# A change to a kernel

A Trainium2 kernel in raw Bass. Each change is traced through the code before it is run; then its result is given, and at the end why.

## The inputs

From the reference program:

~~~python
kernel_name = 'mk_xattn_ffn_d4_seqx_r8_3eec24'
~~~

The reference program's inputs, by name, type and shape:

~~~text
x: float32 [4, 256, 256]
ctx_2048: float32 [4, 1601, 256]
mask_BxS2_bk0: bool [4, 1601]
L0_ffn_gate_w: float32 [32, 256]
L0_ffn_w_gate_proj: float32 [32, 96, 256]
L0_ffn_w_up_proj: float32 [32, 96, 256]
L0_ffn_w_down_proj: float32 [32, 256, 96]
L1_xattn_decay: float32 []
L1_xattn_W_in: float32 [256, 256]
L1_xattn_b_in: float32 [256]
L1_xattn_W_out: float32 [256, 256]
L1_xattn_b_out: float32 [256]
L1_xattn_gamma: float32 [256]
L1_xattn_beta: float32 [256]
L1_ffn_gate_w: float32 [8, 256]
L1_ffn_router_bias: float32 [8]
L1_ffn_W1: float32 [8, 256, 176]
L1_ffn_W3: float32 [8, 256, 176]
L1_ffn_W2: float32 [8, 176, 256]
L1_ffn_sw1: float32 [352, 256]
L1_ffn_sw3: float32 [352, 256]
L1_ffn_sw2: float32 [256, 352]
L2_xattn_wq: float32 [256, 2048]
L2_xattn_wk: float32 [256, 512]
L2_xattn_wv: float32 [256, 512]
L2_xattn_wo: float32 [2048, 256]
L2_xattn_wk_ctx: float32 [256, 512]
L2_xattn_wv_ctx: float32 [256, 512]
L2_xattn_q_norm_w: float32 [128]
L2_xattn_k_norm_w: float32 [128]
L2_ffn_Wr: float32 [256, 4]
L2_ffn_br: float32 [4]
L2_ffn_Wg: float32 [4, 256, 1024]
L2_ffn_Wu: float32 [4, 256, 1024]
L2_ffn_Wd: float32 [4, 1024, 256]
L3_xattn_Wq: float32 [256, 256]
L3_xattn_Wk: float32 [256, 256]
L3_xattn_Wv: float32 [256, 256]
L3_ffn_w_gate: float32 [1024, 256]
L3_ffn_w_up: float32 [1024, 256]
L3_ffn_w_down: float32 [256, 1024]
~~~

## The kernel

This version passes the check below. Parts that the changes do not touch are left out, as marked.

~~~python
from contextlib import ExitStack
import numpy as np
import concourse.bass as bass
from concourse import mybir
F32 = mybir.dt.float32
F32R = mybir.dt.float32r
BF16 = mybir.dt.bfloat16
F16 = mybir.dt.float16
I32 = mybir.dt.int32
U8 = mybir.dt.uint8
ACT = mybir.ActivationFunctionType
ALU = mybir.AluOpType
AX = mybir.AxisListType
P = 128
B, S, D = 4, 256, 256
DC = D // P
TB = S // P
NT = B * TB
NTOK = B * S
M = 1601
MC = -(-M // P)
# ... lines 22 to 24 left out
LN_EPS = 1e-5
# ... lines 26 to 28 left out
MOE = {"L0": (32, 96, 0), "L1": (8, 176, 352)}
E2, F2 = 4, 1024
TILES2 = NT + E2 - 1
S_PAD = 2112
QH, KH, HD = 16, 4, 128
REP = QH // KH
H3, D3 = 32, 8
HG = 4
NG = H3 // HG
# ... lines 38 to 44 left out
class Steps:
    def __init__(self, sem):
        self.sem, self.base, self.done, self.i, self.per = sem, 0, 0, None, 0
    def then(self, engine, instruction):
        instruction.then_inc(self.sem, 1)
        self.done += 1
        value = self.base + self.done
        engine.wait_ge(self.sem, value if self.i is None else self.i * self.per + value)
# ... lines 53 to 57 left out
def program(nc, t, out):
    with ExitStack() as stack:
        def sem(name):
            return stack.enter_context(nc.semaphore(name))
# ... lines 62 to 66 left out
        def bank(n, width=BANK, at=0):
            return psum[:, n * BANK + at:n * BANK + at + width]
        x = sb("x", [P, NT, D])
        xn = sb("xn", [P, NT, D])
        xT = sb("xT", [P, DC, NTOK])
        ident = sb("ident", [P, P])
        identb = sb("identb", [P, P], BF16)
        identh = sb("identh", [P, P], F16)
        half_power = sb("half_power", [P, 2 * HD])
        zerob = sb("zerob", [1, BANK], BF16)
        ones = sb("ones", [P, P])
        stats = sb("stats", [P, NT, 6])
        mv = sb("mv", [P, NT, 2])
        veps = sb("veps", [P, NT])
        rstd = sb("rstd", [P, NT])
# ... lines 82 to 96 left out
        x_upd = sem("x_upd")
        ln_veps, ln_rstd = sem("ln_veps"), sem("ln_rstd")
        xn_done = sem("xn_done")
        xT_ps = sem("xT_ps")
        xT_cp = sem("xT_cp")
        later_consts, s_pland = sem("later_consts"), sem("s_pland")
        s_in = nc.dram_tensor("s_in_dram", (TILES2 * P, D), F32, kind="Internal").ap()
        s_out = nc.dram_tensor("s_out_dram", (TILES2 * P, D), F32, kind="Internal").ap()
        dve_steps = Steps(sem("dve_steps"))
# ... lines 106 to 108 left out
        UPDATES = [NT, NT, NT, NT, 2 * B * KH * TB, NT, B * NG, NT]
        X_AT = [sum(UPDATES[:k]) for k in range(len(UPDATES) + 1)]
# ... lines 111 to 118 left out
        def norm_vector(v, at, src):
            k = at["k"]
            for n in range(NT):
                ins = v.bn_stats(stats[:, n, :], src[:, n, :])
            dve_steps.then(v, ins)
            for n in range(NT):
                ins = v.bn_aggr(mv[:, n, :], stats[:, n, :])
            dve_steps.then(v, ins)
            v.tensor_scalar(veps[:, :], mv[:, :, 1], LN_EPS, None, ALU.add).then_inc(ln_veps, 1)
            v.wait_ge(ln_rstd, k + 1)
            for n in range(NT):
                v.tensor_scalar(xn[:, n, :], src[:, n, :], mv[:, n, 0:1], rstd[:, n:n + 1],
                                ALU.subtract, ALU.mult).then_inc(xn_done, 1)
        def norm_pool(g, at):
            g.wait_ge(ln_veps, at["k"] + 1)
            g.tensor_tensor(rstd[:, :], veps[:, :], half_power[:, 0:NT], ALU.pow).then_inc(ln_rstd, 1)
        def norm_tensor(pe, at):
            for n in range(NT):
                pe.wait_ge(xn_done, NT * at["k"] + n + 1)
                for c in range(DC):
                    last_t = pe.transpose(bank(2 * c + n // 4, P, (n % 4) * P),
                                          xn[:, n, c * P:(c + 1) * P], ident[:, :])
                if n % 4 == 3:
                    last_t.then_inc(xT_ps, 1)
        def norm_scalar(act, at):
            for q in range(4):
                hf, c = q // 2, q % 2
                act.wait_ge(xT_ps, at["ps"] + hf + 1)
                act.activation(xT[:, c, hf * HALF:(hf + 1) * HALF], bank(2 * c + hf),
                               ACT.Copy).then_inc(xT_cp, 1)
# ... lines 149 to 310 left out
        BLOCKS = [("L0", 0), ("L0", 1), ("L1", 0), ("L1", 1)]
        RUN_A = (0, 1, 2, 3)
        STAGES = list(MOE)
        FIRST = [sum(moe_chunks(name) for name, _ in BLOCKS[:k]) for k in range(len(BLOCKS) + 1)]
# ... lines 315 to 433 left out
        def moe_pool(g, run):
            norm_root(g, NORMS[run[0]][-1], 0)
            first, end = FIRST[run[0]], FIRST[run[-1] + 1]
# ... lines 437 to 485 left out
        def moe_scalar(act, run):
# ... lines 487 to 493 left out
            first, end = FIRST[run[0]], FIRST[run[-1] + 1]
# ... lines 495 to 749 left out
        def turn_weights(pe, k):
            name, _ = BLOCKS[k]
# ... lines 752 to 768 left out
        def moe_tensor(pe, run):
# ... lines 770 to 809 left out
            def down(m):
                k, s = block_of(m), m % 2
                begin, end = m == FIRST[k], m == FIRST[k + 1] - 1
# ... lines 813 to 822 left out
            first, end = FIRST[run[0]], FIRST[run[-1] + 1]
# ... lines 824 to 910 left out
        NS = len(STEPS)
# ... lines 912 to 961 left out
        def need(engine, semaphore, count):
            if not (isinstance(count, int) and count <= 0):
                engine.wait_ge(semaphore, count)
# ... lines 965 to 971 left out
        def l2_turns(engine, turn, steps=None):
# ... lines 973 to 1014 left out
        def l2x_pool(g_):
            def sums(g, c):
# ... lines 1017 to 1023 left out
                first = l2_p[(c - 1) % 3] if j == 1 else l2_acc[k]
# ... lines 1025 to 1028 left out
            def turn(g, slot, n):
                for c in range(NS):
                    at, step = ahead(c, 1, g, n)
                    if g is None and c == SECOND_HALF_AT[1]:
                        norm_root(g_, ATTENTION_NORMS[1], 1)
                    if at is not None:
                        sums(at, step)
                    if n is None:
                        continue
                    if c == 2:
                        g_.wait_ge(l2_qmsd, n + 1)
                        g_.tensor_tensor(l2_qrs[:, :], l2_qms[:, :], half_power[:, 0:U], ALU.pow).then_inc(l2_qrsd, 1)
                    for place, q in enumerate(GROUPS):
                        if c == KSQ_AT[q] + 1:
                            nb = min(4, KC - 4 * q)
                            g_.wait_ge(l2_kmsd, n * KG + (place + 1))
                            g_.tensor_tensor(l2_krs[:, q, 0:nb], l2_kms[:, q, 0:nb], half_power[:, 0:nb], ALU.pow).then_inc(l2_krsd, 1)
                            g_.wait_ge(l2_krsd, n * KG + (place + 1))
                            g_.tensor_tensor(l2_kn[place % 2][:, 0:nb, :], l2_kraw[place % 2][:, 0:nb, :],
                                             l2_krs[:, q, 0:nb].unsqueeze(2).to_broadcast([P, nb, HD]), ALU.mult)\
                                .then_inc(l2_knd, 1)
            l2_turns(g_, turn)
        def l2x_scalar(act):
# ... lines 1052 to 1054 left out
            def exp(g, c):
# ... lines 1056 to 1058 left out
                last = c - 3 if c >= 3 else NS - 2 + c if c < 2 else NS - 3
# ... lines 1060 to 1062 left out
                src = bank(c % 3)[0:r, :]
# ... lines 1064 to 1069 left out
            def turn(g, slot, n):
                new = 1 - slot
                for c in range(NS):
                    if n is not None and c < TB:
# ... lines 1074 to 1076 left out
                        src = bank(shared_bank(n, "project", c))
# ... lines 1078 to 1081 left out
                    elif n is not None and c < NPROJ:
# ... lines 1083 to 1090 left out
                        act.activation(l2_vhi[new][0:r, j, :], kv[0:r, HD:2 * HD], ACT.Copy).then_inc(l2_kvc, 1)
# ... lines 1092 to 1119 left out
                    for k in range(TB):
                        if c == QT_AT[k]:
                            act.wait_ge(l2_qT, n * TB + (k + 1))
                            act.activation(l2_qThi[new][:, k, :], bank(7), ACT.Copy).then_inc(l2_qTh, 1)
            l2_turns(act, turn)
            products(TURNS - 1, 1)
        def l2x_vector(v):
            v.wait_ge(x_upd, X_AT[4])
# ... lines 1128 to 1150 left out
            def add_out(g, k, half):
# ... lines 1152 to 1160 left out
                ins.then_inc(x_upd, 1)
# ... lines 1162 to 1171 left out
            def prepare(c, slot, n):
# ... lines 1173 to 1178 left out
                if TB <= c < NPROJ:
# ... lines 1180 to 1182 left out
                    v.tensor_tensor(l2_vlo[slot][0:r, j, :], bank(shared_bank(n, "project", c), 2 * HD)[0:r, HD:2 * HD],
                                    l2_vhi[slot][0:r, j, :].bitcast(F32), ALU.subtract).then_inc(l2_vl, 1)
# ... lines 1185 to 1201 left out
                if c == 6:
                    v.wait_ge(l2_qrsd, n + 1)
                    v.tensor_tensor(l2_q[:, :, :, :].rearrange("p k r n -> p (k r) n"),
                                    l2_qb[:, :, :, :].rearrange("p k r n -> p (k r) n"),
                                    l2_qrs[:, :].unsqueeze(2).to_broadcast([P, U, HD]), ALU.mult).then_inc(l2_qnd, 1)
# ... lines 1207 to 1230 left out
            def turn(g, slot, n):
                for c in range(NS):
                    at, step = ahead(c, 1, g, n)
                    if at is not None:
                        rest(at, step)
                    if g is None and c == SECOND_HALF_AT[0]:
                        norm_stats(v, x_rows, 1)
                    if g is None and c == SECOND_HALF_AT[2]:
                        attention_rows(v, 1)
                    if n is not None:
                        prepare(c, 1 - slot, n)
                        if c == TOP_AT:
                            tops(n, 0)
                        if c == M_AT:
                            shifts(n, 1 - slot, 0)
                    if g is not None:
                        if c == 0:
                            tops(g, 1)
                        if c == M1_AT:
                            shifts(g, slot, 1)
                        for k, turns_ago in ((0, 0), (1, 1)):
                            if isinstance(g, int) and g < turns_ago:
                                continue
                            if c == SUM_AT[k]:
                                inverse(g - turns_ago, k)
                            for half in range(2):
                                if c == Y_AT[k][half]:
                                    add_out(g - turns_ago, k, half)
# ... lines 1259 to 1262 left out
        def l2x_tensor(pe):
            def scores(g, slot, c):
# ... lines 1265 to 1271 left out
                last = c - 3 if c >= 3 else NS - 2 + c if c < 2 else NS - 3
                need(pe, l2_e, (g * (2 * NS) + 2 * (last + 1)) if c >= 3 else g * (2 * NS) + 2 * (last - NS + 1))
                dst = bank(c % 3)[0:even, :]
                keys = slice(a, a + even)
# ... lines 1276 to 1295 left out
            def sums(g, k):
                pe.wait_ge(l2_accd, g * NS + (TILE_END[k] + 1))
                if k == 1:
                    pe.wait_ge(x_upd, g * (2 * TB) + (X_AT[4] + 2))
# ... lines 1300 to 1302 left out
            def output(g, k, half):
# ... lines 1304 to 1307 left out
                else:
                    pe.wait_ge(x_upd, (g * TB + k) * 2 + (X_AT[4] + 1))
# ... lines 1310 to 1315 left out
            def maxima(g, k):
                pe.wait_ge(l2_top, g * TB + (k + 1))
                pe.transpose(bank(7, P)[0:REP, :], l2_mx[:, k * REP:(k + 1) * REP], ident[:, :]).then_inc(l2_mT, 1)
# ... lines 1319 to 1331 left out
            def search(slot, n, k, h, q):
                i = SEARCH.index((k, h, q))
                a, z = piece_cols(k, q)
                pe.wait_ge(l2_kTh, n * KG + (GROUPS.index(q) + 1))
# ... lines 1336 to 1342 left out
            def project(c, slot, n):
# ... lines 1344 to 1346 left out
                if c < NPROJ:
                    bank_free("project", c, n)
                    dst = bank(shared_bank(n, "project", c))
# ... lines 1350 to 1384 left out
            def turn(g, slot, n):
                for c in range(NS):
# ... lines 1387 to 1401 left out
                    if g is not None:
# ... lines 1403 to 1408 left out
                        if c == M1_AT:
                            if later:
                                pe.wait_ge(x_upd, g * (2 * TB) + X_AT[4])
# ... lines 1412 to 1446 left out
        s_yg = sb("s_yg", [P, NT, D], F32, top)
# ... lines 1448 to 1455 left out
        s_pos = sb("s_pos", [P, NT], I32, top)
# ... lines 1457 to 1465 left out
        (s_guland, s_dland, s_routing, s_routed, s_exp, s_scat, s_hd, s_yd, s_yland, s_got, ff_xTp, ff_xTd, ff_gu, ff_gd, ff_hTp,
         ff_hTd, ff_dn) = (sem(n) for n in (
# ... lines 1468 to 1479 left out
        def top_sync(sp):
# ... lines 1481 to 1487 left out
            sp.wait_ge(x_upd, X_AT[5])
            sp.dma_start(s_rw[:, :, :], t["L2_router"]).then_inc(s_pland, 16)
            sp.dma_start(s_rb[:, :], t["L2_rbias"].to_broadcast([P, E2])).then_inc(s_pland, 16)
            for e in range(E2):
                sp.dma_start(s_wd[:, e, :, :], t["L2_down"][:, e, :, :]).then_inc(s_dland, 16)
            sp.wait_ge(s_scat, 16 * NT)
            for n, (a, z) in enumerate(SX):
                sp.dma_start(s_xs[:, a:z, :], s_in[a * P:z * P, :].rearrange("(i p) d -> p i d", p=P)).then_inc(s_xland[n], 16)
            for i in range(TILES2):
                if i == TILES2 - 1:
                    first_sync(sp)
                sp.wait_ge(s_yd, i + 1)
                sp.dma_start(s_out[i * P:(i + 1) * P, :], s_xs[:, i, :]).then_inc(s_yland, 16)
        def top_pool(g):
            g.wait_ge(s_routed, 3)
            g.wait_ge(s_pland, 64)
            for n in range(NT):
                g.indirect_dma_start(s_in[:, :], bass.IndirectOffsetOnAxis(s_pos[:, n:n + 1], 0), xn[:, n, :], None)\
# ... lines 1506 to 1515 stand in the diff
            act.activation(s_a[:, :, :], s_log[:, :, :], ACT.Exp).then_inc(s_exp, 1)
            act.preload_act_table(ACT.Silu)
            def gate(i):
                for a in range(2):
                    act.wait_ge(ff_gu, 2 * i + a + 1)
                    act.activation(s_g[i % 2][:, a * HF:(a + 1) * HF], bank(a), ACT.Silu).then_inc(ff_gd, 1)
            gate(0)
            for i in range(TILES2):
                if i + 1 < TILES2:
                    gate(i + 1)
                need(act, ff_dn, i - 1)
# ... lines 1527 to 1530 left out
        def top_vector(v):
            v.wait_ge(x_upd, X_AT[5])
# ... lines 1533 to 1542 left out
            v.tensor_tensor(s_log[:, :, :], s_log[:, :, :], wide(s_max[:, :]), ALU.subtract).then_inc(s_routed, 1)
# ... lines 1544 to 1568 left out
            v.tensor_copy(s_pos[:, :], s_posf[:, :]).then_inc(s_routed, 1)
# ... lines 1570 to 1573 left out
            def turned(i):
                v.wait_ge(ff_xTp, i + 1)
                v.tensor_copy(s_xT[:, :, i * P:(i + 1) * P], bank(7, D).rearrange("p (c m) -> p c m", c=DC))\
                    .then_inc(ff_xTd, 1)
            def product(i):
                need(v, ff_hTp, 2 * (i - 1))
# ... lines 1580 to 1582 left out
                    v.tensor_tensor(s_h[i % 2][:, cols], bank(2 + a), s_g[i % 2][:, cols], ALU.mult).then_inc(s_hd, 1)
            turned(0)
            turned(1)
            product(0)
            for i in range(TILES2):
                if i + 1 < TILES2:
                    product(i + 1)
                if i + 2 < TILES2:
# ... lines 1591 to 1599 stand in the diff
            norm_tensor(pe, ln_top)
            pe.wait_ge(xT_cp, ln_top["cp_end"])
            pe.wait_ge(s_pland, 64)
            for n in range(NT):
                for c in range(DC):
                    mm = pe.matmul(bank(7, E2, n * E2), xT[:, c, n * P:(n + 1) * P], s_rw[:, c, :], start=(c == 0), stop=(c == DC - 1))
            mm.then_inc(s_routing, 1)
# ... lines 1607 to 1614 left out
            def turn(i):
                for n, (a, _) in enumerate(SX):
                    if i == a:
                        pe.wait_ge(s_xland[n], 16)
                need(pe, ff_xTd, i)
                for c in range(DC):
                    mm = pe.transpose(bank(7, P, c * P), s_xs[:, i, c * P:(c + 1) * P], ident[:, :])
                mm.then_inc(ff_xTp, 1)
# ... lines 1623 to 1644 left out
            for i in range(TILES2):
# ... lines 1646 to 1654 left out
                if i + 2 < TILES2:
                    turn(i + 2)
                if i == 0:
                    pe.wait_ge(s_dland, 16 * E2)
                down2(i)
        ln_l3x = norm_plan()
        l3 = ExitStack()
        W3 = 4 * D3
        N3 = MC + TB
        NP = NG // 2
        C3 = 2 * MC
# ... lines 1666 to 1671 stand in the diff
        FIRST_HALF, SECOND_HALF, SQUARES, POWER, PAIRS, TURN = (beside(at) for at in (0, 3, 4, 5, 12, 15))
        assert max(TURN) < STEPS3 - 3
        assert PT * (NP - 1) == MC - 1 and N3 - PT * (NP - 1) <= PT and N3 == 2 * NG - 1
        assert C3 % 2 == 0 and (2 * C3) % 4 == 0 and NP % 2 == 0
        def ring(i, c):
            return (i * C3 + c) % 4
        l3_wq = sb("l3_wq", [P, DC, D], F32, l3)
        l3_xb = sb("l3_xb", [P, DC, S], F32, l3)
        l3_v1 = sb("l3_v1", [P, MC, H3, D3], F32, l3)
        l3_kT1 = sb("l3_kT1", [P, NG, MC * P], F16, l3)
        l3_qT1 = sb("l3_qT1", [P, NG, HG, S], F16, l3)
        l3_vs = [sb(f"l3_vs{n}", [P, MC, HG, 32], F32, l3) for n in range(2)]
# ... lines 1684 to 1689 left out
        l3_v0 = sb("l3_v0", [P, MC, H3, D3], F32, l3)
# ... lines 1691 to 1695 left out
        l3_ct = [sb(f"l3_ct{m}", [P, DC, P], F32, l3) for m in range(PT)]
        l3_wkv = sb("l3_wkv", [P, DC, 2 * D], F32, l3)
        l3_raw = [sb(f"l3_raw{n}", [P, D], F32, l3) for n in range(PT)]
        l3_sq = sb("l3_sq", [P, D], F32, l3)
        l3_n = sb("l3_n", [P, D], F32, l3)
        l3_ms = [sb(f"l3_ms{n}", [P, H3], F32, l3) for n in range(PT)]
        l3_rs = [sb(f"l3_rs{n}", [P, H3], F32, l3) for n in range(PT)]
        l3_pairs = [sb(f"l3_pairs{n}", [P, H3, 4, D3], F16, l3) for n in range(2)]
# ... lines 1704 to 1709 stand in the diff
             "l3_od l3_oT").split())
        def l3_steps(step):
# ... lines 1712 to 1722 stand in the diff
            part, k = slice(n * W3, (n + 1) * W3), t - MC
            return l3_qT0[part, :, n, k * P:(k + 1) * P], turned_bank(t).rearrange("p (g m) -> p g m", g=NG)[part, :, :]
        def l3_tile(sp, b, j, m):
            sp.dma_start(l3_ct[m][:, :, :], t["ctx_tiles"][b, bass.ds(j, 1)].rearrange("o p c m -> p (o c) m"))\
                .then_inc(l3_cland[m], 16)
        def first_sync(sp):
            sp.wait_ge(ff_gu, 2 * TILES2)
            sp.dma_start(l3_wkv[:, :, :], t["L3_kv"]).then_inc(l3_wland, 16)
            for m in range(PT):
# ... lines 1732 to 1883 stand in the diff
            def stage(b, n, before):
                need(g, l3_vsd, n + b * NG)
                g.wait_ge(l3_pv, before)
                g.tensor_tensor(l3_none2[:, :], half_power[:, 0:1], half_power[:, 0:1], ALU.mult)
                g.tensor_copy(l3_vs[n % 2][:, :, :, 0:D3], l3_v[b % 2][:, :, n * HG:(n + 1) * HG, :]).then_inc(l3_vsd, 1)
            def power(new, q):
                g.wait_ge(l3_msd, new * N3 + q + 1)
                g.tensor_tensor(l3_rs[q % PT][:, :], l3_ms[q % PT][:, :], half_power[:, 0:H3], ALU.pow).then_inc(l3_rsd, 1)
            def step(b, new, s):
# ... lines 1893 to 1897 left out
                elif j == 0 and new is not None:
                    g.wait_ge(l3_kvd, 2 * (new * N3 + MC))
# ... lines 1900 to 1903 left out
        def l3x_scalar(act):
            first_scalar(act)
            def pair(b, i, odd):
                for c in range(C3):
                    act.wait_ge(l3_s, i * (2 * C3) + (b * (NP * C3) + odd * C3 + c + 1))
                    act.activation(l3_p[ring(odd, c)][:, :], psum[:, (c % 2) * 2 * BANK:(c % 2 + 1) * 2 * BANK], ACT.Exp,
                                   scale=float(D3) ** -0.5).then_inc(l3_e, 1)
            for b in range(B):
                with act.Fori(0, NP // 2) as i:
                    for odd in range(2):
                        pair(b, i, odd)
        def l3x_vector(v):
            first_vector(v)
            v.wait_ge(l3_init, 2)
            heads = l3_heads
            def squares(new, q):
                k, m = new * N3 + q, q % PT
                raw = l3_raw[m][:, :]
                v.wait_ge(l3_kv, k + 1)
                if q < MC:
                    v.tensor_copy(raw, bank(6, D)).then_inc(l3_kvd, 1)
                    v.tensor_copy(l3_v[new % 2][:, q, :, :], heads(bank(6, D, D))).then_inc(l3_kvd, 1)
                else:
                    v.tensor_copy(raw, bank(6, D)).then_inc(l3_kvd, 2)
                v.wait_ge(l3_kvd, k * 2 + 2)
                dve_steps.then(v, v.tensor_tensor(l3_sq[:, :], raw, raw, ALU.mult))
                dve_steps.then(v, v.tensor_reduce(l3_ms[m][:, :], heads(l3_sq[:, :]), AX.X, ALU.add))
                v.tensor_scalar(l3_ms[m][:, :], l3_ms[m][:, :], 1.0 / D3, RMS_EPS, ALU.mult, ALU.add)\
                    .then_inc(l3_msd, 1)
            def pairs(new, q):
                m = q % PT
                v.wait_ge(l3_rsd, new * N3 + q + 1)
                norm = heads(l3_n[:, :])
                dve_steps.then(v, v.tensor_tensor(norm, heads(l3_raw[m][:, :]),
                                                  l3_rs[m][:, :].unsqueeze(2).to_broadcast([P, H3, D3]), ALU.mult))
                both = norm.unsqueeze(2).to_broadcast([P, H3, 2, D3])
                dst = l3_pairs[q % 2]
                hi, lo = (dst[:, :, 0::2, :], dst[:, :, 1::2, :]) if q < MC else (dst[:, :, 0:2, :], dst[:, :, 2:4, :])
                dve_steps.then(v, v.tensor_copy(hi, both))
                v.tensor_tensor(lo, both, hi, ALU.subtract).then_inc(l3_pd, 1)
            def turned(new, q):
                v.wait_ge(l3_T, new * N3 + q + 1)
                v.memset(l3_none[:, :], 0.0)
                src = bank(7).bitcast(F16).rearrange("p (g m) -> p g m", g=NG)
                if q < MC:
                    ins = v.tensor_copy(l3_kT[new % 2][:, :, q * P:(q + 1) * P], src)
                else:
                    k = q - MC
                    for n in range(HG):
                        part = slice(n * W3, (n + 1) * W3)
                        ins = v.tensor_copy(l3_qT[new % 2][part, :, n, k * P:(k + 1) * P], src[part, :, :])
                ins.then_inc(l3_Td, 1)
            def gather(b, n):
                cols = n % 2 * S
                v.wait_ge(l3_pv, b * STEPS3 + (n + 1) * MC)
                dve_steps.then(v, v.tensor_copy(l3_o[n % 2][:, :], bank(4, S, cols)))
                v.tensor_tensor(l3_o[n % 2][:, :], bank(5, S, cols), l3_o[n % 2][:, :], ALU.add).then_inc(l3_od, 1)
            def add_out(b, n):
                v.wait_ge(l3_oT, b * NG + n + 1)
                got = bank(7, TB * P).rearrange("p (k h d) -> p k h d", k=TB, h=HG)
                dve_steps.then(v, v.reciprocal(l3_rec[:, :, :], got[:, :, :, D3]))
                dve_steps.then(v, v.tensor_tensor(l3_y[:, :, :, :], got[:, :, :, 0:D3],
                                                  l3_rec[:, :, :].unsqueeze(3).to_broadcast([P, TB, HG, D3]), ALU.mult))
                row = x[:, b * TB:(b + 1) * TB, n * (HG * D3):(n + 1) * (HG * D3)]
                v.tensor_tensor(row, row, l3_y[:, :, :, :].rearrange("p k h d -> p k (h d)"), ALU.add).then_inc(x_upd, 1)
# ... lines 1969 to 1974 stand in the diff
                    turned(new, TURN[s - 1])
                if j == OUT_AT and done[0] >= 0:
                    add_out(*done)
                if b == B - 1 and j == OUT_AT and n % 2:
                    f3_early(v, n // 2, 0)
                elif b == B - 1 and j == OUT_AT and n:
                    f3_early(v, n // 2 - 1, 1)
                if new is not None:
                    if s in SQUARES:
                        squares(new, SQUARES[s])
                    if s in PAIRS:
                        pairs(new, PAIRS[s])
# ... lines 1987 to 1990 left out
        def l3x_tensor(pe):
            first_tensor(pe)
            def project(new, q, half):
                k, m = new * N3 + q, q % PT
                context = q < MC
                if half == 0:
                    if context:
                        pe.wait_ge(l3_cland[m], 16 * (new * len(range(m, MC, PT)) + q // PT + 1))
# ... lines 1999 to 2004 left out
                if half == DC - 1:
                    mm.then_inc(l3_kv, 1)
            def turn(b, new, q, s):
                k = new * N3 + q
                pe.wait_ge(l3_pd, k + 1)
                pe.wait_ge(l3_Td, k)
                pe.wait_ge(x_upd, b * NG + (s - OUT_AT) // MC + X_AT[6])
                src = l3_pairs[q % 2][:, :, :, :].rearrange("p h a d -> p (h a d)")
                for n in range(NG):
                    mm = pe.transpose(bank(7).bitcast(F16)[:, n * P:(n + 1) * P], src[:, n * P:(n + 1) * P], identh[:, :])
                mm.then_inc(l3_T, 1)
            def scores(b, s):
# ... lines 2017 to 2022 stand in the diff
                        rows = slice(a * 2 * W3, (a + 1) * 2 * W3)
                        queries = l3_qT[b % 2][rows, n, 2 * a:2 * a + 2, :].rearrange("p h s -> p (h s)")
                        mm = pe.matmul(bank(s % 2 * 2 + a)[r:r + 32, :],
                                       l3_kT[b % 2][rows, n, j * P + r:j * P + r + 32], queries, start=True, stop=True)
                mm.then_inc(l3_s, 1)
            def values(b, s):
                n, j = s // MC, s % MC
                if j == 0:
                    pe.wait_ge(l3_vsd, b * NG + n + 1)
                    need(pe, l3_od, b * NG + n)
                pe.wait_ge(l3_e, b * STEPS3 + s + 1)
                for h in range(HG):
# ... lines 2035 to 2039 left out
            def output(b, n):
                pe.wait_ge(l3_od, b * NG + n + 1)
                pe.wait_ge(x_upd, b * NG + n + X_AT[6])
                if b + 1 < B:
                    pe.wait_ge(l3_Td, (b + 1) * N3 + sum(1 for at in TURN if at < (n + 1) * MC + OUT_AT))
                for k in range(TB):
                    mm = pe.transpose(bank(7, P, k * P), l3_o[n % 2][:, k * P:(k + 1) * P], ident[:, :])
                mm.then_inc(l3_oT, 1)
            def step(b, new, s):
                n, j = s // MC, s % MC
                done = (b, n - 1) if n else (b - 1, NG - 1)
                if s + 2 < STEPS3:
                    scores(b, s + 2)
                elif new is not None:
                    scores(new, s + 2 - STEPS3)
# ... lines 2055 to 2060 stand in the diff
                    if s in TURN:
                        turn(b, new, TURN[s], s)
                    if s in FIRST_HALF:
                        project(new, FIRST_HALF[s], 0)
                    if s in SECOND_HALF:
                        project(new, SECOND_HALF[s], 1)
            scores(0, 0)
            scores(0, 1)
# ... lines 2069 to 2088 left out
        (f3_wsumd, f3_wtot, f3_wqd, f3_xqd, f3_hread, f3_hsd, f3_hqd) = (sem(n) for n in (
            "f3_wsumd f3_wtot f3_wqd f3_xqd f3_hread f3_hsd f3_hqd").split())
        ROOTS = ATTENTION_NORMS[-1] + 1
        BEFORE_LAST = (B - 1) * TB
        def f3_stats(v, first, end):
# ... lines 2094 to 2099 left out
            v.tensor_scalar(veps[:, first:end], mv[:, first:end, 1], LN_EPS, None, ALU.add).then_inc(h_ve, 1)
        def f3_root(g, part):
            first, end = (0, BEFORE_LAST) if part == 0 else (BEFORE_LAST, NT)
            g.wait_ge(h_ve, ROOTS + part + 1)
            g.tensor_tensor(rstd[:, first:end], veps[:, first:end], half_power[:, 0:end - first], ALU.pow).then_inc(h_rs, 1)
        def f3_rows(v, part, first, end):
            v.wait_ge(h_rs, ROOTS + part + 1)
# ... lines 2107 to 2121 left out
        def f3_turned(v, b, at):
            v.wait_ge(ff_xTp, TILES2 + b + 1)
            v.tensor_scalar(f3_xT[:, :, b * S:(b + 1) * S], bank(at).rearrange("p (c s) -> p c s", c=DC), MAGIC, None,
                            ALU.subtract).then_inc(ff_xTd, 1)
        def f3_ternary(v, n):
            dve_steps.then(v, v.tensor_scalar(f3_w[n], f3_w[n], f3_wr[:, n:n + 1], MAGIC, ALU.mult, ALU.add))
            dve_steps.then(v, v.tensor_scalar(f3_w[n], f3_w[n], MAGIC - 1, MAGIC + 1, ALU.max, ALU.min))
            v.wait_ge(l3_vsd, (B - 1) * NG)
            v.tensor_scalar(f3_wq[n], f3_w[n], MAGIC, None, ALU.subtract).then_inc(f3_wqd, 1)
        def f3_early(v, i, half):
            if (i, half) == (0, 0):
                v.wait_ge(x_upd, X_AT[6] + (B - 1) * NG)
# ... lines 2134 to 2175 left out
        def l3f_sync(sp):
# ... lines 2177 to 2179 left out
            for b in range(B):
                sp.wait_ge(x_upd, X_AT[7] + (b + 1) * TB)
# ... lines 2182 to 2185 left out
        def l3f_vector(v):
# ... lines 2187 to 2200 left out
            def add_rows(n):
                v.wait_ge(ff_dn, TILES2 + n + 1)
                v.scalar_tensor_tensor(x[:, n, :], bank(6 + n % 2, D), f3_hd[:, n:n + 1], x[:, n, :], ALU.mult, ALU.add)\
                    .then_inc(x_upd, 1)
            v.wait_ge(x_upd, X_AT[7])
# ... lines 2206 to 2216 left out
        def l3f_scalar(act):
            act.preload_act_table(ACT.Silu)
            act.wait_ge(x_upd, X_AT[7])
# ... lines 2220 to 2225 left out
            for n in range(NT):
# ... lines 2227 to 2231 left out
                for a in range(2):
                    act.wait_ge(ff_hTp, 2 * (TILES2 + n) + a + 1)
                    act.activation(f3_hT[n % 2][:, a * FC // 2:(a + 1) * FC // 2, :].rearrange("p c n -> p (c n)"), bank(4 + a),
                                   ACT.Copy, bias=-MAGIC).then_inc(ff_hTd, 1)
# ... lines 2236 to 2273 left out
        def _(sp):
# ... lines 2275 to 2282 left out
        def _(g):
# ... lines 2284 to 2294 left out
        def _(act):
# ... lines 2296 to 2305 left out
        def _(v):
# ... lines 2307 to 2315 left out
        def _(pe):
# ... lines 2317 to 2324 left out
def kernel(**inputs):
# ... lines 2326 to 2346 left out
    e0, h0, _ = MOE["L0"]
# ... lines 2348 to 2405 left out
    for name, value in data.items():
        value = _np.ascontiguousarray(value)
# ... lines 2408 to 2415 left out
~~~

## The check

Each version is built for the chip and then run in the instruction-level simulator with its race detector on. The run must end, and the outputs must be finite and agree with the reference within bounds. A version can fail by a data race, a semaphore race, a deadlock, NaN or inf, wrong values, a read of memory that it has not written, or a refusal by the build. The simulator fills memory that was never written with NaN and refuses most reads of bytes that still belong to an earlier tile.

## Change 1, to the kernel above

~~~diff
--- before.py
+++ after.py
@@ -1506,10 +1506,6 @@
                     .then_inc(s_scat, 16)
             g.wait_ge(ff_gu, 2 * TILES2)
             g.memset(l3_qT0[:, :, :, :].rearrange("p g h s -> p (g h s)").bitcast(F32), 0.0).then_inc(l3_init, 1)
-            g.wait_ge(s_yland, 16 * TILES2)
-            for n in range(NT):
-                g.indirect_dma_start(s_yg[:, n, :], None, s_out[:, :], bass.IndirectOffsetOnAxis(s_pos[:, n:n + 1], 0))\
-                    .then_inc(s_got, 16)
         def top_scalar(act):
             act.preload_act_table(ACT.Exp)
             act.wait_ge(s_routed, 1)
@@ -1591,9 +1587,16 @@
                     turned(i + 2)
                 v.wait_ge(ff_dn, i + 1)
                 v.tensor_copy(s_xs[:, i, :], bank(6, D)).then_inc(s_yd, 1)
-        def combine(v):
-            v.wait_ge(s_got, 16 * NT)
-            for n in range(NT):
+        def gather_rows(g, first, end):
+            for n in range(first, end):
+                g.indirect_dma_start(s_yg[:, n, :], None, s_out[:, :], bass.IndirectOffsetOnAxis(s_pos[:, n:n + 1], 0))\
+                    .then_inc(s_scat if n < TB else s_got, 16)
+        def combine(v, first, end):
+            if first == 0:
+                v.wait_ge(s_scat, 16 * (NT + TB))
+            else:
+                v.wait_ge(s_got, 16 * (NT - TB))
+            for n in range(first, end):
                 v.scalar_tensor_tensor(x[:, n, :], s_yg[:, n, :], s_w[:, n:n + 1], x[:, n, :], ALU.mult, ALU.add).then_inc(x_upd, 1)
         def top_tensor(pe):
             pe.wait_ge(x_upd, X_AT[5])
@@ -1666,6 +1669,7 @@
         PT = 4
         STEPS3 = NG * MC
         OUT_AT = 2
+        REST_TURN = [5, 8, 11]
         APART = 6
         def beside(at):
             return {q * APART + at: q for q in range(N3)}
@@ -1704,6 +1708,7 @@
         l3_v, l3_kT, l3_qT = [l3_v0, l3_v1], [l3_kT0, l3_kT1], [l3_qT0, l3_qT1]
         l3.close()
         l3_cland = sems("l3_cland", PT)
+        l3_hid, l3_qd = sem("l3_hid"), sem("l3_qd")
         (l3_xland, l3_wland, l3_init, l3_kv, l3_kvd, l3_msd, l3_rsd, l3_pd, l3_T, l3_Td, l3_vsd, l3_s, l3_e, l3_pv,
          l3_od, l3_oT) = (sem(n) for n in (
              "l3_xland l3_wland l3_init l3_kv l3_kvd l3_msd l3_rsd l3_pd l3_T l3_Td l3_vsd l3_s l3_e l3_pv "
@@ -1712,11 +1717,40 @@
             for b in range(B):
                 for s in range(STEPS3):
                     step(b, b + 1 if b + 1 < B else None, s)
-        KEY_BANKS, TURN_BANKS, QUERY_BANKS = (0, 1, 2, 3), (7, 5), (4, 6)
-        def source(t):
-            return bank(KEY_BANKS[t % PT] if t < MC else QUERY_BANKS[t - MC], 2 * D)
+        KEY_BANKS, TURN_BANKS, NORM_BANK, QUERY_BANK = (0, 1, 2, 3), (7, 5), 6, 4
+        ORDER = [*range(MC - PT), *range(MC, N3), *range(MC - PT, MC)]
+        QUERIES_AT = ORDER.index(MC)
+        COMBINE_AT, NORM_AT, REST_AT = 3, 5, 7
+        LN_K, LN_PS, LN_CP = ln_l3x["k"], ln_l3x["ps"], ln_l3x["cp"]
+        REST_ROUNDS = NT // TB - 1
+        LN_CP_END = LN_CP + DC + REST_ROUNDS
+        def source(p):
+            t = ORDER[p]
+            return bank(KEY_BANKS[p % PT], 2 * D) if t < MC else bank(QUERY_BANK, D, (t - MC) * D)
         def turned_bank(t):
-            return bank(TURN_BANKS[t % 2]).bitcast(F16)
+            return bank(TURN_BANKS[t % 2] if t < MC else (NORM_BANK, QUERY_BANK)[t - MC]).bitcast(F16)
+        def rows_stats(v, first, end):
+            for n in range(first, end):
+                ins = v.bn_stats(stats[:, n, :], x[:, n, :])
+            dve_steps.then(v, ins)
+            for n in range(first, end):
+                ins = v.bn_aggr(mv[:, n, :], stats[:, n, :])
+            dve_steps.then(v, ins)
+            v.tensor_scalar(veps[:, first:end], mv[:, first:end, 1], LN_EPS, None, ALU.add).then_inc(ln_veps, 1)
+        def rows_root(g, part, first, end):
+            g.wait_ge(ln_veps, LN_K + part + 1)
+            g.tensor_tensor(rstd[:, first:end], veps[:, first:end], half_power[:, 0:end - first], ALU.pow).then_inc(ln_rstd, 1)
+        def rows_norm(v, part, first, end):
+            v.wait_ge(ln_rstd, LN_K + part + 1)
+            for n in range(first, end):
+                v.tensor_scalar(xn[:, n, :], x[:, n, :], mv[:, n, 0:1], rstd[:, n:n + 1], ALU.subtract, ALU.mult)\
+                    .then_inc(xn_done, 1)
+        def rows_turn(pe, part, at):
+            pe.wait_ge(xn_done, NT * LN_K + (part + 1) * TB)
+            for k in range(TB):
+                for c in range(DC):
+                    mm = pe.transpose(bank(at, P, c * S + k * P), xn[:, part * TB + k, c * P:(c + 1) * P], ident[:, :])
+            mm.then_inc(xT_ps, 1)
         def l3_heads(ap):
             return ap.rearrange("p (h d) -> p h d", d=D3)
         def query_part(t, n):
@@ -1732,152 +1766,189 @@
                 l3_tile(sp, 0, m, m)
         def first_scalar(act):
             act.preload_act_table(ACT.Sqrt)
-            def square(t):
-                act.wait_ge(l3_kv, t + 1)
-                need(act, l3_msd, t - PT + 1)
-                act.activation(l3_raw[t % PT][:, :], source(t)[:, 0:D], ACT.Square).then_inc(l3_kvd, 1 if t < MC else 2)
-            def value(t):
-                act.activation(l3_v0[:, t, :, :].rearrange("p h d -> p (h d)"), source(t)[:, D:2 * D], ACT.Copy).then_inc(l3_kvd, 1)
-            def root(t):
-                act.wait_ge(l3_msd, t + 1)
-                need(act, l3_pd, t - PT + 1)
-                act.activation(l3_rs[t % PT][:, :], l3_ms[t % PT][:, :], ACT.Sqrt).then_inc(l3_rsd, 1)
-            def keys(t):
-                act.wait_ge(l3_T, t + 1)
+            def square(p):
+                query = ORDER[p] >= MC
+                act.wait_ge(l3_kv, QUERIES_AT + TB if query else p + 1)
+                need(act, l3_msd, p - PT + 1)
+                act.activation(l3_raw[p % PT][:, :], source(p)[:, 0:D], ACT.Square).then_inc(l3_kvd, 2 if query else 1)
+            def value(p):
+                act.activation(l3_v0[:, ORDER[p], :, :].rearrange("p h d -> p (h d)"), source(p)[:, D:2 * D], ACT.Copy)\
+                    .then_inc(l3_kvd, 1)
+            def root(p):
+                act.wait_ge(l3_msd, p + 1)
+                need(act, l3_hid, p - PT + 1)
+                act.activation(l3_rs[p % PT][:, :], l3_ms[p % PT][:, :], ACT.Sqrt).then_inc(l3_rsd, 1)
+            def keys(p):
+                t = ORDER[p]
+                act.wait_ge(l3_T, p + 1)
                 act.activation(l3_kT0[:, :, t * P:(t + 1) * P], turned_bank(t).rearrange("p (g m) -> p g m", g=NG), ACT.Copy)\
-                    .then_inc(l3_Td, 1)
-            for t in range(MC):
-                square(t)
-                value(t)
-                if t >= 1:
-                    root(t - 1)
-                if t >= PT:
-                    keys(t - PT)
-            root(MC - 1)
-            for t in range(MC - PT, MC):
-                keys(t)
-            norm_scalar(act, ln_l3x)
-            for t in range(MC, N3):
-                square(t)
-            for t in range(MC, N3):
-                root(t)
-            act.wait_ge(l3_init, 1)
-            act.wait_ge(l3_T, N3 - 1)
-            for n in range(HG):
-                dst, src = query_part(N3 - 2, n)
-                ins = act.activation(dst, src, ACT.Copy)
-            ins.then_inc(l3_Td, 1)
+                    .then_inc(l3_Td, 1 if t < MC - 1 else 1 + TB)
+            def queries(p):
+                act.wait_ge(l3_init, 1)
+                act.wait_ge(l3_T, p + 1)
+                for n in range(HG):
+                    dst, src = query_part(ORDER[p], n)
+                    ins = act.activation(dst, src, ACT.Copy)
+                ins.then_inc(l3_qd, 1)
+            def turned(p):
+                if ORDER[p] < MC:
+                    keys(p)
+                elif ORDER[p] == MC:
+                    queries(p)
+            for p in range(N3):
+                if p == QUERIES_AT - 1:
+                    act.wait_ge(xT_ps, LN_PS + 1)
+                    for c in range(DC):
+                        act.activation(xT[:, c, 0:S], bank(NORM_BANK, S, c * S), ACT.Copy).then_inc(xT_cp, 1)
+                square(p)
+                if ORDER[p] < MC:
+                    value(p)
+                if p >= 1:
+                    root(p - 1)
+                if p >= PT:
+                    turned(p - PT)
+            root(N3 - 1)
+            for p in range(N3 - PT, N3):
+                turned(p)
             act.preload_act_table(ACT.Exp)
         def first_vector(v):
-            def mean(t):
-                v.wait_ge(l3_kvd, 2 * t + (1 if t < MC else 2))
-                need(v, l3_rsd, t - PT + 1)
-                ms = l3_ms[t % PT][:, :]
-                dve_steps.then(v, v.tensor_reduce(ms, l3_heads(l3_raw[t % PT][:, :]), AX.X, ALU.add))
+            def mean(p):
+                v.wait_ge(l3_kvd, 2 * p + (2 if ORDER[p] >= MC else 1))
+                need(v, l3_rsd, p - PT + 1)
+                ms = l3_ms[p % PT][:, :]
+                dve_steps.then(v, v.tensor_reduce(ms, l3_heads(l3_raw[p % PT][:, :]), AX.X, ALU.add))
                 dve_steps.then(v, v.tensor_scalar(ms, ms, 1.0 / D3, RMS_EPS, ALU.mult, ALU.add))
                 v.reciprocal(ms, ms).then_inc(l3_msd, 1)
-            def pairs(t):
-                v.wait_ge(l3_rsd, t + 1)
-                need(v, l3_pd, t)
-                need(v, l3_T, t - 1)
-                norm = l3_heads(l3_n[:, :])
-                dve_steps.then(v, v.tensor_tensor(norm, l3_heads(source(t)[:, 0:D]),
-                                                  l3_rs[t % PT][:, :].unsqueeze(2).to_broadcast([P, H3, D3]), ALU.mult))
-                both = norm.unsqueeze(2).to_broadcast([P, H3, 2, D3])
-                dst = l3_pairs[t % 2]
-                hi, lo = (dst[:, :, 0::2, :], dst[:, :, 1::2, :]) if t < MC else (dst[:, :, 0:2, :], dst[:, :, 2:4, :])
-                dve_steps.then(v, v.tensor_copy(hi, both))
-                v.tensor_tensor(lo, both, hi, ALU.subtract).then_inc(l3_pd, 1)
-            for t in range(MC):
-                mean(t)
-                if t >= 1:
-                    pairs(t - 1)
-                if t == COMBINE_AT:
-                    combine(v)
-                    v.wait_ge(x_upd, X_AT[6])
-                    norm_vector(v, ln_l3x, x)
-            pairs(MC - 1)
-            for t in range(MC, N3):
-                mean(t)
-            for t in range(MC, N3):
-                pairs(t)
+            def pairs(p):
+                v.wait_ge(l3_rsd, p + 1)
+                need(v, l3_pd, p - 1)
+                need(v, l3_T, p - 1)
+                hi, _, norm, both = pair_parts(p)
+                dve_steps.then(v, v.tensor_tensor(norm, l3_heads(source(p)[:, 0:D]),
+                                                  l3_rs[p % PT][:, :].unsqueeze(2).to_broadcast([P, H3, D3]), ALU.mult))
+                v.tensor_copy(hi, both).then_inc(l3_hid, 1)
+            for p in range(N3):
+                mean(p)
+                if p >= 1:
+                    pairs(p - 1)
+                if p == COMBINE_AT + 1:
+                    combine(v, 0, TB)
+                    v.wait_ge(x_upd, X_AT[5] + TB)
+                    rows_stats(v, 0, TB)
+                if p == NORM_AT + 1:
+                    rows_norm(v, 0, 0, TB)
+                if p == REST_AT + 1:
+                    combine(v, TB, NT)
+            pairs(N3 - 1)
+            last = QUERIES_AT + 1
             v.wait_ge(l3_init, 1)
-            v.wait_ge(l3_T, N3)
+            v.wait_ge(l3_T, last + 1)
             for n in range(HG):
-                dst, src = query_part(N3 - 1, n)
+                dst, src = query_part(ORDER[last], n)
                 ins = v.tensor_copy(dst, src)
-            ins.then_inc(l3_Td, 1)
+            ins.then_inc(l3_qd, 1)
+        def pair_parts(p):
+            norm = l3_heads((l3_n, l3_sq)[p % 2][:, :])
+            both = norm.unsqueeze(2).to_broadcast([P, H3, 2, D3])
+            dst = l3_pairs[p % 2]
+            if ORDER[p] < MC:
+                return dst[:, :, 0::2, :], dst[:, :, 1::2, :], norm, both
+            return dst[:, :, 0:2, :], dst[:, :, 2:4, :], norm, both
         def first_pool(g):
-            g.wait_ge(x_upd, X_AT[6])
-            norm_pool(g, ln_l3x)
-            for n in range(2):
+            def low(p):
+                g.wait_ge(l3_hid, p + 1)
+                hi, lo, _, both = pair_parts(p)
+                g.tensor_tensor(lo, both, hi, ALU.subtract).then_inc(l3_pd, 1)
+            def ones_at(n):
                 pool_steps.then(g, g.memset(l3_vs[n][:, :, :, :], 0.0))
                 pool_steps.then(g, g.memset(l3_vs[n][:, 0:MC - 1, :, D3:D3 + 1], 1.0))
                 for a in range(0, ML, 64):
                     z = min(a + 64, ML)
                     pool_steps.then(g, g.memset(l3_vs[n][a:z, MC - 1, :, D3:D3 + 1], 1.0))
-                if n == 0:
-                    g.wait_ge(l3_kvd, 2 * MC)
-                    g.tensor_copy(l3_vs[0][:, :, :, 0:D3], l3_v0[:, :, 0:HG, :]).then_inc(l3_vsd, 1)
+            low(0)
+            g.wait_ge(s_yland, 16 * TILES2)
+            gather_rows(g, 0, TB)
+            low(1)
+            gather_rows(g, TB, TB + 2)
+            low(2)
+            gather_rows(g, TB + 2, TB + 4)
+            low(3)
+            gather_rows(g, TB + 4, NT)
+            rows_root(g, 0, 0, TB)
+            for p in range(PT, N3):
+                low(p)
+                if p == QUERIES_AT:
+                    ones_at(0)
+            g.wait_ge(x_upd, X_AT[6])
+            ones_at(1)
+            g.wait_ge(l3_kvd, 2 * N3)
+            g.tensor_copy(l3_vs[0][:, :, :, 0:D3], l3_v0[:, :, 0:HG, :]).then_inc(l3_vsd, 1)
+            rows_root(g, 1, TB, NT)
             g.memset(l3_qT[1][:, :, :, :].rearrange("p g h s -> p (g h s)").bitcast(F32), 0.0).then_inc(l3_init, 1)
         def first_tensor(pe):
             pe.wait_ge(l3_wland, 16)
             pe.wait_ge(s_hd, 2 * TILES2)
-            def context(t):
+            def context(p):
+                t = ORDER[p]
                 pe.wait_ge(l3_cland[t % PT], 16 * (t // PT + 1))
-                if t >= PT:
-                    pe.wait_ge(l3_kvd, 2 * (t - PT + 1))
-                    pe.wait_ge(l3_pd, t - PT + 1)
+                if p >= PT:
+                    pe.wait_ge(l3_kvd, 2 * (p - PT + 1))
+                    pe.wait_ge(l3_hid, p - PT + 1)
                 for c in range(DC):
-                    mm = pe.matmul(source(t), l3_ct[t % PT][:, c, :], l3_wkv[:, c, :], start=(c == 0), stop=(c == DC - 1))
+                    mm = pe.matmul(source(p), l3_ct[t % PT][:, c, :], l3_wkv[:, c, :], start=(c == 0), stop=(c == DC - 1))
                 mm.then_inc(l3_kv, 1)
-            def turn(t):
-                pe.wait_ge(l3_pd, t + 1)
+            def queries(p):
+                k = ORDER[p] - MC
+                if k == 0:
+                    pe.wait_ge(xT_cp, LN_CP + DC)
+                    pe.wait_ge(l3_wland, 32)
+                for c in range(DC):
+                    mm = pe.matmul(source(p), xT[:, c, k * P:(k + 1) * P], l3_wq[:, c, :], start=(c == 0), stop=(c == DC - 1))
+                mm.then_inc(l3_kv, 1)
+            def turn(p):
+                t = ORDER[p]
+                pe.wait_ge(l3_pd, p + 1)
                 if t < 2:
                     pe.wait_ge(ff_xTd, TILES2)
                     pe.wait_ge(ff_hTd, 2 * TILES2)
-                else:
+                elif t < MC:
                     pe.wait_ge(l3_Td, t - 1)
-                src = l3_pairs[t % 2][:, :, :, :].rearrange("p h a d -> p (h a d)")
+                elif t == N3 - 1:
+                    pe.wait_ge(l3_hid, p + 1)
+                src = l3_pairs[p % 2][:, :, :, :].rearrange("p h a d -> p (h a d)")
                 for n in range(NG):
                     mm = pe.transpose(turned_bank(t)[:, n * P:(n + 1) * P], src[:, n * P:(n + 1) * P], identh[:, :])
                 mm.then_inc(l3_T, 1)
-            for t in range(MC):
-                context(t)
-                if t >= PT - 1:
-                    turn(t - PT + 1)
-            for t in range(MC - PT + 1, MC):
-                turn(t)
-            pe.wait_ge(l3_kvd, 2 * MC)
-            norm_tensor(pe, ln_l3x)
-            pe.wait_ge(xT_cp, ln_l3x["cp_end"])
-            pe.wait_ge(l3_wland, 32)
-            pe.wait_ge(s_yd, TILES2)
-            for t in range(MC, N3):
-                k = t - MC
-                for c in range(DC):
-                    mm = pe.matmul(source(t)[:, 0:D], xT[:, c, k * P:(k + 1) * P], l3_wq[:, c, :], start=(c == 0), stop=(c == DC - 1))
-                mm.then_inc(l3_kv, 1)
-            for t in range(MC, N3):
-                turn(t)
-        COMBINE_AT = 6
+            for p in range(N3):
+                if ORDER[p] < MC:
+                    context(p)
+                else:
+                    queries(p)
+                if p == QUERIES_AT - 2:
+                    pe.wait_ge(s_yd, TILES2)
+                    rows_turn(pe, 0, NORM_BANK)
+                if p >= PT - 1:
+                    turn(p - PT + 1)
+            for p in range(N3 - PT + 1, N3):
+                turn(p)
         def l3x_sync(sp):
             for b in range(B):
                 if b:
                     sp.wait_ge(l3_kv, b * N3)
                     for m in range(PT):
                         l3_tile(sp, b, m, m)
+                else:
+                    sp.wait_ge(s_yland, 16 * TILES2)
+                    sp.dma_start(l3_wq[:, :, :], t["L3_q"]).then_inc(l3_wland, 16)
                 with sp.Fori(0, NP - 2) as i:
                     for m in range(PT):
                         sp.wait_ge(l3_kv, i * PT + (b * N3 + m + 1))
                         l3_tile(sp, b, i * PT + (PT + m), m)
                 sp.wait_ge(l3_kv, b * N3 + (MC - PT))
                 l3_tile(sp, b, MC - 1, 0)
-                if b == 0:
-                    sp.wait_ge(x_upd, X_AT[6])
-                    sp.dma_start(l3_wq[:, :, :], t["L3_q"]).then_inc(l3_wland, 16)
-                    sp.wait_ge(xT_cp, ln_l3x["cp_end"])
-                else:
+                if b == 1:
+                    sp.wait_ge(xT_cp, LN_CP_END)
+                if b:
                     sp.dma_start(l3_xb[:, :, :], xT[:, :, b * S:(b + 1) * S]).then_inc(l3_xland, 16)
         def l3x_pool(g):
             first_pool(g)
@@ -1969,6 +2040,15 @@
             def step(b, new, s):
                 n, j = s // MC, s % MC
                 done = (b, n - 1) if n else (b - 1, NG - 1)
+                if b == 0 and s == 0:
+                    v.wait_ge(x_upd, X_AT[6])
+                    rows_stats(v, TB, NT)
+                if b == 0 and s == 2:
+                    rows_norm(v, 1, TB, NT)
+                if b == 0 and s in REST_TURN:
+                    part = REST_TURN.index(s) + 1
+                    v.wait_ge(xT_ps, LN_PS + part + 1)
+                    v.tensor_copy(xT[:, :, part * S:(part + 1) * S], bank(7).rearrange("p (c m) -> p c m", c=DC)).then_inc(xT_cp, 1)
                 if j == 0 and done[0] >= 0:
                     gather(*done)
                 if new is not None and s - 1 in TURN:
@@ -2017,6 +2097,7 @@
                 n, j = s // MC, s % MC
                 if s == 0:
                     pe.wait_ge(l3_Td, (b + 1) * N3)
+                    pe.wait_ge(l3_qd, TB)
                 need(pe, l3_e, b * STEPS3 + s - 1)
                 for r in range(0, P, 32):
                     for a in range(2):
@@ -2055,6 +2136,10 @@
                 values(b, s)
                 if j == OUT_AT and done[0] >= 0:
                     output(*done)
+                if b == 0 and s in REST_TURN:
+                    part = REST_TURN.index(s) + 1
+                    pe.wait_ge(xT_cp, LN_CP + DC + part - 1)
+                    rows_turn(pe, part, 7)
                 if new is None:
                     f3_beside(pe, n // 2, n % 2 * MC + j)
                 else:
~~~

### Trace

1. Hunks in order.
 - `top_pool`: removes the wait on `s_yland` and the NT gathers into `s_yg`.
 - `gather_rows` and `combine` are split by range; the first TB gathers increment `s_scat`, the rest `s_got`.
 - Constants: `REST_TURN = [5, 8, 11]`. New semaphores: `l3_hid`, `l3_qd`.
 - `ORDER`, `source`, `turned_bank`: queries move to positions 9 and 10 and use bank 4; the first row turn uses bank 6. `rows_stats`, `rows_root`, `rows_norm`, `rows_turn` replace the whole-tensor norm.
 - `first_scalar`, `first_vector`, `first_pool`, `first_tensor` are rewritten by position; `low` moves the low half of the pairs to Pool.
 - `l3x_sync`: the `l3_wq` load now follows `s_yland`; the wait on `xT_cp` moves to b == 1.
 - `l3x_vector` step: rest of the norm at b = 0, s = 0, 2, 5, 8, 11. `scores` adds a wait on `l3_qd`. `l3x_tensor` step adds `rows_turn(pe, part, 7)`.

2. Numbers. NT = 8, TB = 2, MC = 13, N3 = 15, PT = 4, NG = 8, DC = 2, STEPS3 = 104. `ORDER` is 0..8, 13, 14, 9..12, so QUERIES_AT = 9.

3. Can the gathers' use of `s_scat` blur two waits? SP waits for 16·8 = 128 before it loads `s_xs`. The gathers run only after `g.wait_ge(s_yland, 16 * TILES2)`, which SP's later stores feed, so no gather increment can meet the 128. `combine(v, 0, TB)` waits for 160, the full sum of ten DMAs; the second part waits for 96 on `s_got`, the full sum of six. The Trainium skill's page on DMA makes only the full count proof that all data landed, and both waits ask for it. Closed.

4. Counts on `l3_kvd`. Key positions give 1 (square) + 1 (value), query positions give 2, all from ScalarE. `mean(p)` waits for 2p+1 or 2p+2, so p = 0 asks 1, p = 9 asks 20, p = 14 asks 29. Total 30 = 2·N3, which is what Pool asks before it copies `l3_v0`. Consistent.

5. Bank 4 with two queries: `queries(9)` writes columns 0..255 and `queries(10)` columns 256..511. Could ScalarE read while TensorE writes the same bank? `square` waits for `l3_kv` at QUERIES_AT + TB = 11, after both groups. VectorE's `pairs(9)` and ScalarE's `square(10)` could touch bank 4 together only if unordered: `pairs(9)` follows `mean(10)`, which waits for `l3_kvd` 22, given by `square(10)`. Ordered. The turn of tile 14 goes to bank 4 after `pe.wait_ge(l3_hid, p + 1)` with p = 10, that is 11, so both readers are finished.

6. Does the first-phase pipeline move? TensorE at p = 7 runs `rows_turn(pe, 0, 6)`, which needs `xn_done` from `rows_norm` in VectorE's p = 6 pass. That needs `ln_rstd` at LN_K+1, from Pool after `low(3)` and the gathers, and `ln_veps` at LN_K+1 from VectorE's p = 4 pass. `low(3)` needs `l3_hid` 4 from `pairs(3)`, issued before `combine(v, 0, TB)` in the same pass. ScalarE at p = 8 waits for `xT_ps` LN_PS+1, given at TensorE's p = 7 before `turn(4)`. `queries(9)` then needs `xT_cp` LN_CP+2, given by ScalarE at p = 8. ScalarE at p = 9 needs `l3_kv` 11, past `turn(6)`, which needs `l3_pd` 7 and `l3_Td` 5; `keys(4)` gives the latter at ScalarE's p = 8. It moves.

7. Pool in the tail of `first_pool`: for p = 4..14 it runs `low(p)`, with `ones_at(0)` after p = 9. `low(9)` follows `pairs(9)`, in VectorE's p = 10 pass, after `combine(v, TB, NT)` in the p = 8 pass. Thus `l3_vs[0]` is written after the rows of `s_yg` are consumed. `x_upd` at X_AT[6] and `l3_kvd` at 30 both arrive.

8. Next on Pool comes `rows_root(g, 1, TB, NT)`, whose first line is `g.wait_ge(ln_veps, LN_K + part + 1)`, that is LN_K + 2. Who gives it? `ln_veps` held LN_K before this norm, since the old `norm_pool` waited for `at["k"] + 1` as its one new increment. `rows_stats(v, 0, TB)` gives LN_K + 1. The only other call is `rows_stats(v, TB, NT)` under `if b == 0 and s == 0` in the step of `l3x_vector`.

9. Can VectorE reach that step? `l3x_vector` begins `first_vector(v)` then `v.wait_ge(l3_init, 2)`, and the step loop comes after it. That line lies between hunks and is unchanged.

10. Who brings `l3_init` to 2? The first increment is the memset of `l3_qT0` in `top_pool`. The second is the memset of `l3_qT[1]`, the last line of `first_pool`, and it now stands after `rows_root(g, 1, TB, NT)`. So Pool waits for `ln_veps` LN_K+2 before it issues the memset, and VectorE waits for `l3_init` 2 before it issues `rows_stats(v, TB, NT)`. Each is in program order on its own queue. In the old version `norm_pool` depended on `norm_vector` inside `first_vector`, ahead of the `l3_init` wait.

11. Could something else break the cycle? A third increment of `l3_init` would have to be in unprinted lines; the old wait for 2 matches the two printed memsets. `first_vector` is printed in full and has no second `rows_stats`. No schedule escapes the cycle. TensorE can issue the early scores, and ScalarE their exponentials, but VectorE never starts step 0.

12. Remaining places. `rows_turn(pe, part, 7)` at s = 5, 8, 11 waits for `xT_cp` LN_CP+2, +3, +4, and VectorE adds one after each `xT_ps`; this chain is ordered had it been reached. `l3_qd` is incremented by ScalarE and VectorE once each and awaited at 2, the full sum.

13. `l3_wq` is now loaded after `s_yland` only, while `s_yg` is still being gathered. Whether their bytes overlap depends on allocations ahead of `s_yg` and the `sb` helper, which are left out. An overlap would be a data race, but printed lines do not show one.

14. Weighing: the cycle Pool `ln_veps` → VectorE `l3_init` → Pool is certain from printed lines on every schedule. The possible overlap of `l3_wq` is unproved. The forecast is that the run will stop with Pool and VectorE waiting on each other at the start of the third layer's main loop.

Verdict before the run: it deadlocks (chance of passing: 3 in 100).

### Result

The version deadlocked.

~~~text
DeadlockException: Deadlock detected!
simulate(): machine quiescent with 43 timeline(s) still parked — deadlock:
  core 0 I-1801: parked on SemWait { wait: SyncWait { sync_type: semaphore, id: 103, ant_name: Some("ln_veps"), wait_mode: sem_ge_imm, wait_value: Some(4), wait_reg: None }, receive_overhead_ns: 35 }
  core 0 I-22534: parked on SemWait { wait: SyncWait { sync_type: semaphore, id: 105, ant_name: Some("xn_done"), wait_mode: sem_ge_imm, wait_value: Some(20), wait_reg: None }, receive_overhead_ns: 29 }
~~~

## Trying a fix

Steps 8 to 10 found this fault. I-1801, parked on `ln_veps` at 4, is Pool in `rows_root(g, 1, TB, NT)`, where LN_K + 2 gives LN_K = 2. I-22534, parked on `xn_done` at 20 = 8·2 + 2·2, is TensorE in `rows_turn` for part 1. The `l3_init` increment must precede that root.

~~~diff
--- before.py
+++ after.py
@@ -1884,6 +1884,6 @@
             g.wait_ge(l3_kvd, 2 * N3)
             g.tensor_copy(l3_vs[0][:, :, :, 0:D3], l3_v0[:, :, 0:HG, :]).then_inc(l3_vsd, 1)
+            g.memset(l3_qT[1][:, :, :, :].rearrange("p g h s -> p (g h s)").bitcast(F32), 0.0).then_inc(l3_init, 1)
             rows_root(g, 1, TB, NT)
-            g.memset(l3_qT[1][:, :, :, :].rearrange("p g h s -> p (g h s)").bitcast(F32), 0.0).then_inc(l3_init, 1)
         def first_tensor(pe):
             pe.wait_ge(l3_wland, 16)
~~~

Pool now raises `l3_init` to 2 without VectorE's second statistics, so VectorE reaches step 0, gives `ln_veps` 4, and Pool answers with `ln_rstd` before step 2. The memset still follows the waits on `x_upd` and `l3_kvd`, and no count changes. The remaining risk is the part of the main loop that never ran: the row turns through bank 7 are ordered by `xT_cp` and `xT_ps`, but overlaps in left-out allocations could still show. Chance of passing: 86 in 100.

The patched version passed the check.

The run confirms that the swap breaks the cycle and that the rest of the main loop, with the row turns in bank 7, passes the check; the patched version was not run on a chip. The patch cures the fault: it moves Pool's memset ahead of the root and the root's wait on `ln_veps`, and adds no wait. It keeps every part of the change, and the memset keeps the waits on `x_upd` and `l3_kvd` ahead of it.

## Why change 1 failed

The rule comes from the code. Each queue issues in program order, so a wait placed ahead of the increment that another engine needs can close a cycle.

The old kernel had the same `l3_init` wait. There `norm_vector` ran inside `first_vector`, ahead of that wait, and Pool needed no later statistics before its second memset.

These are ordinary semaphore waits that can never be met. By the Trainium skill's page on debugging hangs, whose first cause is an unsatisfiable set of waits, a chip would hang too (not run).

The trace in hindsight. The forecast was right, by the real cause. Steps 8 to 10 decided it. VectorE's wait for `l3_init` 2 is not among the printed lines of the message; the code gives it, and the repair, which only moves the increment ahead of the root, bears it out.

The recounted values hold: `s_scat` 160, `s_got` 96, `l3_kvd` 30, `l3_kv` 11, and `xT_cp` LN_CP+2 to +4.

Step 13 rested on left-out allocations. The patched version leaves the `l3_wq` load where the change put it, and the check found no race there. Step 11's reliance on no unseen third `l3_init` increment is settled by the deadlock. Step 12's reading of the row turns, which the failing version never completed, is consistent with the passing run.

To carry over. When a computation is split and its later part moves past an existing wait on one engine, list what the other engine must receive from that part before it gives the awaited increment; here an unchanged `l3_init` wait closed the cycle.
